# MoE token dispatch: row width, zero-filled row table, clamped gather indices, private scatter rows for empty slots

A Trainium2 kernel in Tile, reviewed for correctness before it was run.

## The reference

~~~python
import numpy as np
import jax
import jax.numpy as jnp
def _softmax(x, axis=-1):
    return jax.nn.softmax(x, axis=axis)
def _gelu(x):
    return jax.nn.gelu(x, approximate=True)
def _silu(x):
    return jax.nn.silu(x)
def _sigmoid(x):
    return jax.nn.sigmoid(x)
def _layernorm(x, axis=-1, eps=1e-5):
    m = jnp.mean(x, axis=axis, keepdims=True)
    v = jnp.var(x, axis=axis, keepdims=True)
    return (x - m) / jnp.sqrt(v + eps)
def _scatter_add(tgt, idx, src, axis=0):
    return tgt.at[idx].add(src)
def _segment_sum(src, seg, n):
    return jax.ops.segment_sum(src, seg, n)
kernel_name = 'mk_adj_ffn_d2_adj_256_bab71f'
def setup_inputs(seed: int = 0):
    np.random.seed(seed)
    _w = jnp.asarray
    def _rec_inputs():
        import jax
        import jax.numpy as jnp
        _gk = jax.random.key(seed)
        x = -0.0005207 + 1.001 * jax.random.normal(jax.random.fold_in(_gk, 1), (2708, 256), jnp.float32)
        _w = (1.0 + jnp.arange(2708, dtype=jnp.float32)) ** -0.5
        _w = _w / _w.mean()
        _pij = jnp.clip(0.00590842 * _w[:, None] * _w[None, :], 0.0, 1.0)
        _a = jax.random.uniform(jax.random.fold_in(_gk, 2), (2708, 2708)) < _pij
        adj = _a.astype(jnp.int32)
        return x, adj
    x, adj = _rec_inputs()
    def _L0_gnn_setup():
        import jax, jax.numpy as jnp
        import numpy as np
        NEG_INF = -9000000000000000.0
        key = jax.random.key(seed)
        k1, k2, k3, k4 = jax.random.split(key, 4)
        N, F_IN, F_OUT = (8192, 256, 256)
        x = jax.random.normal(k1, (N, F_IN), dtype=jnp.float32)
        adj = jax.random.randint(k2, (N, N), 0, 2, dtype=jnp.int32)
        W = jax.random.normal(k3, (F_OUT, F_IN), dtype=jnp.float32) * (1.0 / np.sqrt(F_IN))
        a = jax.random.normal(k4, (2 * F_OUT,), dtype=jnp.float32) * (1.0 / np.sqrt(2 * F_OUT))
        return {'x': x, 'adj': adj, 'W': W, 'a': a}
    _L0_gnn_all = _L0_gnn_setup()
    _L0_gnn_in = {k: v for k, v in _L0_gnn_all.items() if k in ('W', 'a', )}
    del _L0_gnn_all
    def _L0_ffn_setup():
        import jax, jax.numpy as jnp
        import numpy as np
        TOP_K = 2
        key = jax.random.key(seed)
        ks = jax.random.split(key, 4)
        B, L, D, H, E = (8, 4096, 256, 1024, 8)
        s = 0.02
        return {'x': jax.random.normal(ks[0], (B, L, D), jnp.float32), 'Wg': jax.random.normal(ks[1], (D, E), jnp.float32) * s, 'bg': jnp.zeros((E,), jnp.float32), 'W1': jax.random.normal(ks[2], (E, D, H), jnp.float32) * s, 'b1': jnp.zeros((E, H), jnp.float32), 'W2': jax.random.normal(ks[3], (E, H, D), jnp.float32) * s, 'b2': jnp.zeros((E, D), jnp.float32)}
    _L0_ffn_all = _L0_ffn_setup()
    _L0_ffn_in = {k: v for k, v in _L0_ffn_all.items() if k in ('Wg', 'bg', 'W1', 'b1', 'W2', 'b2', )}
    del _L0_ffn_all
    def _L1_gnn_setup():
        import jax, jax.numpy as jnp
        import numpy as np
        MIN_NORM = 1e-15
        EPS = 1e-07
        MASK_FILL = -9000000000000000.0
        def logmap0(x, c):
            K = 1.0 / c
            sqrtK = K ** 0.5
            y = x[:, 1:]
            y_norm = jnp.clip(jnp.linalg.norm(y, axis=-1, keepdims=True), MIN_NORM)
            theta = jnp.clip(x[:, :1] / sqrtK, 1.0 + EPS)
            res = sqrtK * jnp.arccosh(theta) * y / y_norm
            return jnp.concatenate([jnp.zeros_like(x[:, :1]), res], axis=1)
        def proj(x, c):
            K = 1.0 / c
            y = x[:, 1:]
            x0 = jnp.sqrt(K + jnp.sum(y * y, axis=-1, keepdims=True))
            return jnp.concatenate([x0, y], axis=1)
        def expmap0(u, c):
            K = 1.0 / c
            sqrtK = K ** 0.5
            x = u[:, 1:]
            x_norm = jnp.clip(jnp.linalg.norm(x, axis=-1, keepdims=True), MIN_NORM)
            theta = x_norm / sqrtK
            res = jnp.concatenate([sqrtK * jnp.cosh(theta), sqrtK * jnp.sinh(theta) * x / x_norm], axis=1)
            return proj(res, c)
        key = jax.random.key(seed)
        k1, k2, k3, k4, k5 = jax.random.split(key, 5)
        N, D_in, D_out = (8192, 256, 256)
        x = jax.random.normal(k1, (N, D_in), dtype=jnp.float32)
        adj = jax.random.randint(k2, (N, N), 0, 2, dtype=jnp.int32)
        W_gcn = jax.random.normal(k3, (D_in - 1, D_out - 1), dtype=jnp.float32)
        std_w = 1.414 * (2.0 / (D_out + D_out)) ** 0.5
        W_att = jax.random.normal(k4, (D_out, D_out), dtype=jnp.float32) * std_w
        std_a = 1.414 * (2.0 / (2 * D_out + 1)) ** 0.5
        a_att = jax.random.normal(k5, (2 * D_out, 1), dtype=jnp.float32) * std_a
        return {'x': x, 'adj': adj, 'k': 1, 'W_gcn': W_gcn, 'W_att': W_att, 'a_att': a_att}
    _L1_gnn_all = _L1_gnn_setup()
    _L1_gnn_in = {k: v for k, v in _L1_gnn_all.items() if k in ('W_gcn', 'W_att', 'a_att', )}
    del _L1_gnn_all
    def _L1_ffn_setup():
        import jax, jax.numpy as jnp
        import numpy as np
        B, S, H, F, E, K = (8, 4096, 256, 512, 16, 2)
        EPS = 1e-05
        key = jax.random.key(seed)
        ks = jax.random.split(key, 9)
        sc = 0.02
        return {'x': jax.random.normal(ks[0], (B, S, H), dtype=jnp.float32), 'gate_w': jax.random.normal(ks[1], (H, E), dtype=jnp.float32) * sc, 'gate_b': jnp.zeros((E,), dtype=jnp.float32), 'w1': jax.random.normal(ks[2], (E, H, F), dtype=jnp.float32) * sc, 'b1': jnp.zeros((E, F), dtype=jnp.float32), 'w2': jax.random.normal(ks[3], (E, F, H), dtype=jnp.float32) * sc, 'b2': jnp.zeros((E, H), dtype=jnp.float32), 'gamma': jnp.ones((H,), dtype=jnp.float32), 'beta': jnp.zeros((H,), dtype=jnp.float32)}
    _L1_ffn_all = _L1_ffn_setup()
    _L1_ffn_in = {k: v for k, v in _L1_ffn_all.items() if k in ('gate_w', 'gate_b', 'w1', 'b1', 'w2', 'b2', 'gamma', 'beta', )}
    del _L1_ffn_all
    return {
        "x": x,
        "adj": adj,
        "L0_gnn_W": _L0_gnn_in["W"],
        "L0_gnn_a": _L0_gnn_in["a"],
        "L0_ffn_Wg": _L0_ffn_in["Wg"],
        "L0_ffn_bg": _L0_ffn_in["bg"],
        "L0_ffn_W1": _L0_ffn_in["W1"],
        "L0_ffn_b1": _L0_ffn_in["b1"],
        "L0_ffn_W2": _L0_ffn_in["W2"],
        "L0_ffn_b2": _L0_ffn_in["b2"],
        "L1_gnn_W_gcn": _L1_gnn_in["W_gcn"],
        "L1_gnn_W_att": _L1_gnn_in["W_att"],
        "L1_gnn_a_att": _L1_gnn_in["a_att"],
        "L1_ffn_gate_w": _L1_ffn_in["gate_w"],
        "L1_ffn_gate_b": _L1_ffn_in["gate_b"],
        "L1_ffn_w1": _L1_ffn_in["w1"],
        "L1_ffn_b1": _L1_ffn_in["b1"],
        "L1_ffn_w2": _L1_ffn_in["w2"],
        "L1_ffn_b2": _L1_ffn_in["b2"],
        "L1_ffn_gamma": _L1_ffn_in["gamma"],
        "L1_ffn_beta": _L1_ffn_in["beta"],
    }
def reference(x, adj, L0_gnn_W, L0_gnn_a, L0_ffn_Wg, L0_ffn_bg, L0_ffn_W1, L0_ffn_b1, L0_ffn_W2, L0_ffn_b2, L1_gnn_W_gcn, L1_gnn_W_att, L1_gnn_a_att, L1_ffn_gate_w, L1_ffn_gate_b, L1_ffn_w1, L1_ffn_b1, L1_ffn_w2, L1_ffn_b2, L1_ffn_gamma, L1_ffn_beta):
    import jax
    import jax.numpy as jnp
    def _L0_gnn_ref(x, adj, W, a):
        import jax, jax.numpy as jnp
        import numpy as np
        NEG_INF = -9000000000000000.0
        h = x @ W.T
        F_OUT = h.shape[1]
        a1, a2 = (a[:F_OUT], a[F_OUT:])
        s_i = h @ a1
        s_j = h @ a2
        e = jax.nn.leaky_relu(s_i[:, None] + s_j[None, :], negative_slope=0.2)
        att = jnp.where(adj > 0, e, jnp.asarray(NEG_INF, dtype=e.dtype))
        att = jax.nn.softmax(att, axis=1)
        h_prime = att @ h
        return h_prime
    def _L0_ffn_ref(x, Wg, bg, W1, b1, W2, b2):
        import jax, jax.numpy as jnp
        import numpy as np
        TOP_K = 2
        B, L, D = x.shape
        E = W1.shape[0]
        xf = x.reshape(-1, D)
        gate_logits = xf @ Wg + bg
        top_w, top_i = jax.lax.top_k(gate_logits, TOP_K)
        top_w = jax.nn.softmax(top_w, axis=-1)
        w_dense = jnp.sum(jax.nn.one_hot(top_i, E, dtype=xf.dtype) * top_w[..., None], axis=1)
        out = jnp.zeros_like(xf)
        for e in range(E):
            h = jax.nn.gelu(xf @ W1[e] + b1[e], approximate=False)
            out = out + w_dense[:, e:e + 1] * (h @ W2[e] + b2[e])
        return out.reshape(B, L, D)
    def _L1_gnn_ref(x, adj, k, W_gcn, W_att, a_att):
        import jax, jax.numpy as jnp
        import numpy as np
        MIN_NORM = 1e-15
        EPS = 1e-07
        MASK_FILL = -9000000000000000.0
        def logmap0(x, c):
            K = 1.0 / c
            sqrtK = K ** 0.5
            y = x[:, 1:]
            y_norm = jnp.clip(jnp.linalg.norm(y, axis=-1, keepdims=True), MIN_NORM)
            theta = jnp.clip(x[:, :1] / sqrtK, 1.0 + EPS)
            res = sqrtK * jnp.arccosh(theta) * y / y_norm
            return jnp.concatenate([jnp.zeros_like(x[:, :1]), res], axis=1)
        def proj(x, c):
            K = 1.0 / c
            y = x[:, 1:]
            x0 = jnp.sqrt(K + jnp.sum(y * y, axis=-1, keepdims=True))
            return jnp.concatenate([x0, y], axis=1)
        def expmap0(u, c):
            K = 1.0 / c
            sqrtK = K ** 0.5
            x = u[:, 1:]
            x_norm = jnp.clip(jnp.linalg.norm(x, axis=-1, keepdims=True), MIN_NORM)
            theta = x_norm / sqrtK
            res = jnp.concatenate([sqrtK * jnp.cosh(theta), sqrtK * jnp.sinh(theta) * x / x_norm], axis=1)
            return proj(res, c)
        c = float(k)
        N = x.shape[0]
        logx = logmap0(x, c)
        Wx = logx[:, 1:] @ W_gcn
        tmp = jnp.concatenate([jnp.zeros((N, 1), x.dtype), Wx], axis=1)
        fun7 = proj(expmap0(tmp, c), c)
        h_in = logmap0(fun7, c)
        h = h_in @ W_att
        F_ = h.shape[1]
        e = h @ a_att[:F_] + (h @ a_att[F_:]).T
        att = jnp.where(adj > 0, e, MASK_FILL)
        att = jax.nn.softmax(att, axis=1)
        h_prime = att @ h
        emb = jax.nn.elu(h_prime)
        emb = proj(emb, c)
        out = expmap0(jax.nn.sigmoid(logmap0(emb, c)), c)
        return out
    def _L1_ffn_ref(x, gate_w, gate_b, w1, b1, w2, b2, gamma, beta):
        import jax, jax.numpy as jnp
        import numpy as np
        B, S, H, F, E, K = (8, 4096, 256, 512, 16, 2)
        EPS = 1e-05
        gate_logits = x @ gate_w + gate_b
        topk_vals, topk_idx = jax.lax.top_k(gate_logits, K)
        topk_w = jax.nn.softmax(topk_vals, axis=-1)
        h = jax.nn.relu(jnp.einsum('bsh,ehf->bsef', x, w1) + b1)
        expert_out = jnp.einsum('bsef,efh->bseh', h, w2) + b2
        sel = jnp.take_along_axis(expert_out, topk_idx[:, :, :, None], axis=2)
        moe = jnp.sum(topk_w[..., None] * sel, axis=2)
        y = x + moe
        mu = jnp.mean(y, axis=-1, keepdims=True)
        var = jnp.var(y, axis=-1, keepdims=True)
        return (y - mu) / jnp.sqrt(var + EPS) * gamma + beta
    x = x + _L0_gnn_ref(_layernorm(x, axis=-1), adj, L0_gnn_W, L0_gnn_a)
    x = x + _L0_ffn_ref((_layernorm(x, axis=-1))[None], L0_ffn_Wg, L0_ffn_bg, L0_ffn_W1, L0_ffn_b1, L0_ffn_W2, L0_ffn_b2)[0]
    x = x + _L1_gnn_ref(_layernorm(x, axis=-1), adj, 1, L1_gnn_W_gcn, L1_gnn_W_att, L1_gnn_a_att)
    x = x + _L1_ffn_ref((_layernorm(x, axis=-1))[None], L1_ffn_gate_w, L1_ffn_gate_b, L1_ffn_w1, L1_ffn_b1, L1_ffn_w2, L1_ffn_b2, L1_ffn_gamma, L1_ffn_beta)[0]
    return x
~~~

## The kernel before

This version read memory that it had not written, or went out of bounds:

~~~text
RuntimeError: Attempt to read data for sbuf tensor xr_967 (id: 202) accessed memory that's partially uninitialized
~~~

Parts that the change does not touch are left out, as marked.

~~~python
import math
from contextlib import ExitStack
import concourse.bass as bass
import concourse.tile as tile
from concourse import mybir
from concourse.masks import make_identity
from concourse._compat import with_exitstack
F32 = mybir.dt.float32
F32R = mybir.dt.float32r
F8 = mybir.dt.float8e4
BF16 = mybir.dt.bfloat16
ET = mybir.EngineType
LANDED = mybir.DependencyInfo(mybir.DependencyClass.Sync, mybir.DependencyReason.DATA)
I32 = mybir.dt.int32
U8 = mybir.dt.uint8
AF = mybir.ActivationFunctionType
OP = mybir.AluOpType
AX = mybir.AxisListType
PSUM = bass.MemoryType.PSUM
DRAM = bass.MemoryType.DRAM
P = 128
LN_EPS = 1e-5
TINY = 2.0 ** -100
MIN_NORM = 1e-15
THETA_EPS = 2.0 ** -23
# ... lines 26 to 51 left out
):
    nc = tc.nc
    ctx.enter_context(tc.manual_schedule(engines={ET.PE, ET.Activation, ET.DVE, ET.SP}))
    N, D = x.shape
    DC = D // P
    T = -(-N // P)
    TF = N // P
    TAIL = N - TF * P
    assert D == 256 and 0 < TAIL < P and T == TF + 1
    tiles = [(t, P if t < TF else TAIL) for t in range(T)]
    pairs = [tiles[k:k + 2] for k in range(0, T, 2)]
    RW = D + 16
    def pipeline(items, *steps):
        for n in range(len(items) + len(steps) - 1):
            for k in reversed(range(len(steps))):
                if 0 <= n - k < len(items):
                    steps[k](items[n - k])
    W = T * P
    const = ctx.enter_context(tc.tile_pool(name="const", bufs=1))
    big = ctx.enter_context(tc.tile_pool(name="big", bufs=1))
    row = ctx.enter_context(tc.tile_pool(name="row", bufs=2))
    stage = {}
    def psum_stage(**tags):
# ... lines 75 to 78 left out
        stage["pool"] = stage["scope"].enter_context(
            tc.tile_pool(name=f"psum{stage['n']}", bufs=1, space=PSUM))
        stage["tags"] = tags
    ctx.callback(lambda: stage["scope"].close())
    def ps_tile(name, tag, dtype=F32):
        return stage["pool"].tile([P, 2048 // mybir.dt.size(dtype)], dtype, name=name, tag=tag,
# ... lines 85 to 89 left out
    def row_tile(name, bufs=3):
        return row.tile([P, D], F32, name=name, tag=name, bufs=bufs)
    psum_stage(wide=2, mt=2, acc=4)
    sm = ctx.enter_context(tc.tile_pool(name="scalars", bufs=1))
    def broadcast_rows(name, src, offset, n, queue=nc.gpsimd, pool=const):
        tl = pool.tile([P, n], F32, name=name)
# ... lines 96 to 99 left out
    def rows_in_chunks(name, src, pool=const, queue=nc.gpsimd):
        tl = pool.tile([P, DC, src.shape[1]], F32, name=name)
        queue.dma_start(tl, src.rearrange("(c p) f -> p c f", p=P))
        return tl
    x_all = big.tile([P, T, D], F32, name="x_all")
    def load_x(t0, t1):
        nc.sync.dma_start(
            x_all[:, t0:t1, :], x[t0 * P:t1 * P, :].rearrange("(t p) d -> p t d", p=P)
        )
    mask_scope = ExitStack()
    mask_t = mask_scope.enter_context(tc.tile_pool(name="mask", bufs=1)).tile(
        [P, T, W], F8, name="mask_t")
    a0_scope = ExitStack()
    a0_pool = a0_scope.enter_context(tc.tile_pool(name="a0", bufs=1))
    rows_ad = {}
    def load_adj(i, r):
        ad = a0_pool.tile([P, N], I32, name="ad", bufs=2)
        nc.sync.dma_start(ad[:r], adj[i * P:i * P + r, :])
        rows_ad[i] = ad
    w0_rows = rows_in_chunks("w0_rows", L0_gnn_W, a0_pool, nc.sync)
    load_x(0, 4)
    a0 = [broadcast_rows(f"a0_{k}", L0_gnn_a, k * D, D, nc.sync, a0_pool) for k in range(2)]
    load_x(4, 10)
    load_adj(*tiles[0])
    load_x(10, 16)
    load_adj(*tiles[1])
    load_x(16, TF)
    nc.sync.dma_start(x_all[:TAIL, TF, :], x[TF * P:N, :])
    ident = const.tile([P, P], F32, name="ident")
    make_identity(nc, ident)
    ident_bf = const.tile([P, P], BF16, name="ident_bf")
    nc.gpsimd.tensor_copy(ident_bf, ident)
    minus_one = const.tile([P, 1], F32, name="minus_one")
    nc.gpsimd.memset(minus_one, -1.0)
    eps = const.tile([P, 1], F32, name="eps")
# ... lines 135 to 137 left out
    w0_t = a0_pool.tile([P, DC, D + 3], F32, name="w0_t")
# ... lines 139 to 145 left out
    def score_weights():
        raw = a0_pool.tile([P, DC, 2], F32, name="raw")
# ... lines 148 to 153 left out
        for k, (which, coef) in enumerate(((1, 0.2), (1, 0.8), (0, 0.8))):
            nc.scalar.activation(w0_t[:, :, D + k], raw[:, :, which], AF.Copy, scale=coef)
    wg0 = rows_in_chunks("wg0", L0_ffn_Wg)
    wg1 = rows_in_chunks("wg1", L1_ffn_gate_w)
    E0, E1 = L0_ffn_Wg.shape[1], L1_ffn_gate_w.shape[1]
    bg0 = broadcast_rows("bg0", L0_ffn_bg, 0, E0)
    bg1 = broadcast_rows("bg1", L1_ffn_gate_b, 0, E1)
    b1_1 = const.tile([E1, L1_ffn_b1.shape[1]], F32, name="b1_1")
    nc.gpsimd.dma_start(b1_1, L1_ffn_b1)
    rank = {}
    for E in (E0, E1):
        rank[E] = const.tile([P, E], F32, name=f"rank{E}")
# ... lines 166 to 168 left out
    def stat(dtype=F32):
        count[0] += 1
        return sm.tile([P, T], dtype, name=f"stat{count[0]}", tag="stat", bufs=32)
    def kept(name, fill=None, cols=T):
        tl = sm.tile([P, cols], F32, name=name)
# ... lines 174 to 176 left out
    def keep(name, a):
        tl = kept(name)
        nc.vector.tensor_copy(tl, a)
        return tl
    def ts(a, s1, op0, s2=None, op1=None):
        o = stat()
        if op1 is None:
# ... lines 184 to 203 left out
    def at_least(a, v):
        o = stat(dtype=U8)
        nc.vector.tensor_scalar(o, a, v, None, op0=OP.is_ge)
        return o
    def sqrt(v):
# ... lines 209 to 215 left out
    def arccosh1p(d):
        dm = ts(d, 1e15, OP.min)
        s = tt(sqrt(tt(ts(dm, 2.0, OP.add), dm, OP.mult)), d, OP.max)
        u = tt(s, d, OP.add)
        z = tt(u, recip(ts(u, 2.0, OP.add)), OP.mult)
        z2 = tt(z, z, OP.mult)
        small = tt(z, series(z2, [2.0 / (2 * k + 1) for k in range(6)]), OP.mult)
        large = ts(act(ts(u, 0.25, OP.mult, 0.25, OP.add), AF.Ln), 2.0 * math.log(2.0), OP.add)
        return where(at_least(u, 0.5), large, small)
    def sinh(a):
        c = ts(a, 1.0, OP.min)
        c2 = tt(c, c, OP.mult)
        small = tt(c, series(c2, [1.0 / math.factorial(2 * k + 1) for k in range(5)]), OP.mult)
        e = act(a, AF.Exp)
        large = ts(tt(e, recip(e), OP.subtract), 0.5, OP.mult)
        return where(at_least(a, 1.0), large, small)
    def norm(sq):
        return sqrt(ts(sq, MIN_NORM * MIN_NORM, OP.max))
    def time_coordinate(n):
        m = ts(n, 1e15, OP.min)
        return tt(sqrt(ts(tt(m, m, OP.mult), 1.0, OP.add)), n, OP.max)
    def arccosh_of_projected(n):
# ... lines 238 to 243 left out
    def ln_head(ln, src, group):
        mv, rstd = ln
        for t, r in group:
            st = row.tile([P, 6], F32, name="bn")
            nc.vector.bn_stats(st[:r], src(t, r))
            nc.vector.bn_aggr(mv[:r, t, :], st[:r])
        lo, n = group[0][0], len(group)
        nc.scalar.activation(rstd[:, lo:lo + n], mv[:, lo:lo + n, 1], AF.Sqrt, bias=eps)
    def ln_tail(ln, group):
        mv, rstd = ln
        lo, n = group[0][0], len(group)
        q, w = stat()[:, :n], stat()[:, :n]
        nc.vector.reciprocal(q, rstd[:, lo:lo + n])
# ... lines 257 to 261 left out
    def ln_apply(dst, src, ln, t, r):
        mv, rstd = ln
        nc.vector.tensor_scalar(dst, src, mv[:r, t, 0:1], rstd[:r, t:t + 1],
                                op0=OP.subtract, op1=OP.mult)
    def x_tile(t, r):
        return x_all[:r, t, :]
# ... lines 268 to 277 left out
    dram = ctx.enter_context(tc.tile_pool(name="dram", bufs=1, space=DRAM))
    w1x = const.tile([P, DC, 2 * D], F32, name="w1x")
    tri = const.tile([P, P], BF16, name="tri")
    nc.gpsimd.memset(tri, 1.0)
    nc.gpsimd.affine_select(out=tri, in_=tri, pattern=[[1, P]], compare_op=OP.is_gt,
                            fill=0.0, base=0, channel_multiplier=-1)
    ones_bf = const.tile([P, P], BF16, name="ones_bf")
    nc.gpsimd.memset(ones_bf, 1.0)
    iota_p = const.tile([P, P], F32, name="iota_p")
    nc.gpsimd.iota(iota_p, pattern=[[1, P]], base=0, channel_multiplier=0,
                   allow_small_or_imprecise_dtypes=True)
    valid = const.tile([P, T], F32, name="valid")
    nc.gpsimd.memset(valid, 1.0)
    nc.gpsimd.affine_select(out=valid, in_=valid, pattern=[[-P, T]], compare_op=OP.is_gt,
                            fill=0.0, base=N, channel_multiplier=-1)
    slots = const.tile([P, P], F32, name="slots")
    nc.gpsimd.iota(slots, pattern=[[P, P]], base=0, channel_multiplier=1,
                   allow_small_or_imprecise_dtypes=True)
    LIMIT = W
    class Router:
        def __init__(self, layer, E, blocks, w_gate, b_gate):
            self.w_gate, self.b_gate, self.E = w_gate, b_gate, E
            self.rows_d = dram.tile([E * LIMIT + blocks * P, RW], F32, name=f"rows_d{layer}")
            self.logits = sm.tile([P, T, E], F32, name=f"logits{layer}")
            nc.gpsimd.memset(self.logits, 0.0)
            self.hot = sm.tile([P, T, 2, E], BF16, name=f"hot{layer}")
            self.top = [kept(f"top{layer}_{k}") for k in range(2)]
            self.place = sm.tile([P, T, 2], I32, name=f"place{layer}")
            self.first = sm.tile([P, T, 2], F32, name=f"first{layer}")
            nc.gpsimd.iota(self.first[:, :, 0], pattern=[[2 * P, T]], base=0,
                           channel_multiplier=2, allow_small_or_imprecise_dtypes=True)
            self.count = sm.tile([P, E], F32, name=f"count{layer}")
            self.base = sm.tile([P, E], F32, name=f"base{layer}")
            for tl in (self.count, self.base):
                nc.gpsimd.iota(tl, pattern=[[LIMIT, E]], base=0, channel_multiplier=0,
                               allow_small_or_imprecise_dtypes=True)
            self.xt, self.ps, self.rows, self.moves = {}, {}, {}, []
        def turn(self, t, r, xr):
            self.rows[t] = xr
            self.xt[t] = turn_rows(xr[:r, :D], r)
        def evict(self, t, r):
            xt = row.tile([P, DC, P], F32, name="xt", bufs=3)
            nc.scalar.copy(xt[:, :, :r], self.xt[t])
            self.xt[t] = xt
        def gate(self, pair):
            ps = ps_wide("gate_ps")[:, :2 * self.E].rearrange("p (t e) -> p t e", e=self.E)
            for q, (t, r) in enumerate(pair):
                project(ps[:r, q], self.xt.pop(t), self.w_gate, r)
            self.ps[pair[0][0]] = ps
        def take(self, pair):
            ps = self.ps.pop(pair[0][0])
            for q, (t, r) in enumerate(pair):
                nc.vector.tensor_tensor(self.logits[:r, t, :], ps[:r, q], self.b_gate[:r], OP.add)
        def pick(self, pair):
            E, lo, n = self.E, pair[0][0], len(pair)
            hi = lo + n
            order = rank[E].unsqueeze(1).to_broadcast([P, n, E])
            seen = self.logits[:, lo:hi]
            for k in range(2):
                m = self.top[k]
                nc.vector.tensor_reduce(m[:, lo:hi], seen, AX.X, OP.max)
                at = row.tile([P, n, E], F32, name="at", tag=f"at{E}", bufs=2)
# ... lines 340 to 342 left out
                first = (self.first[:, lo:hi, 1] if k == 0
                         else row.tile([P, n], F32, name="first"))
# ... lines 345 to 347 left out
                nc.vector.tensor_tensor(self.hot[:, lo:hi, k], order,
                                        first.unsqueeze(2).to_broadcast([P, n, E]), OP.is_equal)
                if k == 0:
                    rest = row.tile([P, n, E], F32, name="rest", tag=f"rest{E}", bufs=2)
# ... lines 352 to 354 left out
            both = row.tile([P, n, E], BF16, name="both", tag=f"both{E}", bufs=2)
            nc.gpsimd.tensor_tensor(both, self.hot[:, lo:hi, 0], self.hot[:, lo:hi, 1], OP.add)
            self.both = both
            for t, r in pair:
                nc.gpsimd.tensor_copy(self.rows[t][:r, D:D + 2], self.first[:r, t])
        def rank(self, pair):
            E, lo, n = self.E, pair[0][0], len(pair)
            hi = lo + n
            bank = ps_wide("rank_ps")
# ... lines 364 to 369 left out
        def number(self, pair):
            E, lo, n = self.E, pair[0][0], len(pair)
            hi = lo + n
            ps, sums = self.ps.pop(lo)
            at = row.tile([P, n, 2, E], F32, name="before", tag=f"before{E}", bufs=2)
            for q in range(n):
                nc.vector.tensor_tensor(at[:, q], ps[:, q],
                                        self.count.unsqueeze(1).to_broadcast([P, 2, E]), OP.add)
                nc.vector.tensor_tensor(self.count, self.count, sums[:, q], OP.add)
            nc.vector.tensor_tensor(at, at, self.hot[:, lo:hi], OP.mult)
            with nc.allow_low_precision(reason="whole numbers below 2 ** 24"):
                nc.vector.tensor_reduce(self.place[:, lo:hi], at, AX.X, OP.add)
            for t, r in pair:
                for k in range(2):
                    ins = nc.gpsimd.indirect_dma_start(
                        out=self.rows_d[:, :], in_=self.rows[t][:r], in_offset=None,
                        out_offset=bass.IndirectOffsetOnAxis(ap=self.place[:r, t, k:k + 1],
                                                             axis=0))
                    for other in self.moves:
                        tc.declare_no_dep(ins.ins, other, reason="rows of different pairs")
                    self.moves.append(ins.ins)
                del self.rows[t]
    def blocks_of(E):
        return (2 * N - E) // P + E
    def experts(layer, router, b1_rows, w1, w2, b2, func, acc_all, early, aside, ready, after):
        E, _, F = w1.shape
        FC = F // P
        NB = blocks_of(E)
        scope = ExitStack()
        plan = scope.enter_context(tc.tile_pool(name=f"plan{layer}", bufs=1))
        pool = scope.enter_context(tc.tile_pool(name=f"experts{layer}", bufs=3))
        early(pool)
        gates_scope = ExitStack()
        gates = gates_scope.enter_context(tc.tile_pool(name=f"gates{layer}", bufs=1))
        rows_d, hot = router.rows_d, router.hot
        outs_d = dram.tile([2 * N + P, D], F32, name=f"outs_d{layer}")
        iota_b = iota_p[:, :NB]
        def small(name, n=E, dtype=F32, pool=gates):
            return pool.tile([P, n], dtype, name=f"{name}{layer}")
        have, need_i, need = small("have"), small("need_i", dtype=I32), small("need")
        nc.vector.tensor_tensor(have, router.count, router.base, OP.subtract)
        nc.vector.tensor_scalar(need_i, have, P - 1.0, None, op0=OP.add)
        nc.vector.tensor_scalar(need_i, need_i, 7, None, op0=OP.arith_shift_right)
        nc.vector.tensor_copy(need, need_i)
        last, start = small("last"), small("start")
        nc.vector.tensor_tensor_scan(last, need, need, 0.0, op0=OP.add, op1=OP.bypass)
        beyond = gates.tile([P, NB, E], F32, name=f"beyond{layer}")
        terms = gates.tile([P, NB, E], F32, name=f"terms{layer}")
        nc.vector.tensor_tensor(beyond, iota_b.unsqueeze(2).to_broadcast([P, NB, E]),
                                last.unsqueeze(1).to_broadcast([P, NB, E]), OP.is_ge)
        def passed(dst, steps):
            nc.vector.tensor_tensor(terms, beyond, steps.unsqueeze(1).to_broadcast([P, NB, E]),
                                    OP.mult)
            nc.vector.tensor_reduce(dst, terms, AX.X, OP.add)
        whose_f, whose = small("whose_f", NB), small("whose", NB, I32, plan)
        nc.vector.tensor_reduce(whose_f, beyond, AX.X, OP.add)
        nc.vector.tensor_scalar(whose, whose_f, E - 1.0, None, op0=OP.min)
        jump, row_f, comes = small("jump"), small("row_f", NB), small("comes", NB, I32, plan)
        nc.vector.tensor_scalar(jump, need, -float(P), float(LIMIT), op0=OP.mult, op1=OP.add)
        passed(row_f, jump)
        nc.vector.tensor_tensor(comes, row_f, slots[:, :NB], OP.add)
        before_load = []
        def load(b):
            e = nc.values_load(whose[0:1, b:b + 1], engines=[ET.SP], min_val=0, max_val=E - 1)
            w1_b = pool.tile([P, DC, F], F32, name="w1_b")
            nc.sync.dma_start(w1_b, w1[bass.ds(e, 1)].rearrange("o (c p) f -> p (o c) f", p=P))
            w2_b = pool.tile([P, FC, D], F32, name="w2_b")
            nc.sync.dma_start(w2_b, w2[bass.ds(e, 1)].rearrange("o (c p) d -> p (o c) d", p=P))
            xg = pool.tile([P, RW], F32, name="xg", bufs=4)
            ins = nc.gpsimd.indirect_dma_start(
                out=xg, out_offset=None, in_=rows_d[:, :],
                in_offset=bass.IndirectOffsetOnAxis(ap=comes[:, b:b + 1], axis=0))
            for other in router.moves:
                tc.add_manual_dep(ins.ins, other.name, LANDED, reason="any pair's row")
            return w1_b, w2_b, xg
        held = [load(b) for b in range(2)]
        nc.vector.tensor_tensor(start, last, need, OP.subtract)
        col = gates.tile([E, 2], F32, name=f"col{layer}")
        junk = gates.tile([E, E], F32, name=f"diag{layer}")
        for k, v in enumerate((start, last)):
            nc.vector.scalar_tensor_tensor(junk, v[:E], 1.0, ident[:E, :E], op0=OP.mult,
                                           op1=OP.mult, accum_out=col[:, k:k + 1])
        under = gates.tile([E, NB], F32, name=f"under{layer}")
        of_block = gates.tile([E, NB], F32, name=f"of_block{layer}")
        nc.vector.tensor_scalar(under, iota_p[:E, :NB], col[:, 1:2], None, op0=OP.is_lt)
        nc.vector.scalar_tensor_tensor(of_block, iota_p[:E, :NB], col[:, 0:1], under,
                                       op0=OP.is_ge, op1=OP.mult)
        bias = plan.tile([P, FC, NB], F32, name=f"bias{layer}")
        for f in range(FC):
            ps = ps_wide("bias_ps")
            nc.tensor.matmul(ps[:, :NB], b1_rows[:, f * P:(f + 1) * P], of_block,
                             start=True, stop=True)
            nc.scalar.copy(bias[:, f, :], ps[:, :NB])
        e2 = act(tt(router.top[1], router.top[0], OP.subtract), AF.Exp)
        w_first = keep(f"wf{layer}", recip(ts(e2, 1.0, OP.add)))
        w_second = keep(f"ws{layer}", tt(e2, w_first, OP.mult))
        wts = plan.tile([P, T, E], F32, name=f"wts{layer}")
        late_w = gates.tile([P, T, E], F32, name=f"late_w{layer}")
        def per_token(v):
            return v.unsqueeze(2).to_broadcast([P, T, E])
        nc.gpsimd.tensor_tensor(wts, hot[:, :, 0], per_token(w_first), OP.mult)
        nc.gpsimd.tensor_tensor(late_w, hot[:, :, 1], per_token(w_second), OP.mult)
        nc.gpsimd.tensor_tensor(wts, wts, late_w, OP.add)
        end, step_e = small("end"), small("step_e")
        bound, full = small("bound", NB), small("full", NB, U8, plan)
        mine = small("mine", NB, F32, plan)
        goes = small("goes", NB, I32, plan)
        nc.vector.scalar_tensor_tensor(end, start, float(P), have, op0=OP.mult, op1=OP.add)
        nc.vector.tensor_scalar(step_e, end, -1.0, None, op0=OP.mult)
        nc.vector.tensor_tensor(step_e[:, :E - 1], end[:, 1:], end[:, :E - 1], OP.subtract)
        passed(bound, step_e)
        nc.vector.scalar_tensor_tensor(full, bound, end[:, 0:1], slots[:, :NB],
                                       op0=OP.add, op1=OP.is_gt)
        nc.vector.tensor_scalar(mine, whose_f, -1.0, float(E), op0=OP.mult, op1=OP.add)
        nc.gpsimd.iota(goes, pattern=[[0, NB]], base=2 * N, channel_multiplier=1)
        gates_scope.close()
        wt_ps, wt_sb = {}, {}
        def b2_turn(t, r):
            wt_ps[t] = ps_wide("wt_ps")
            nc.tensor.transpose(wt_ps[t][:E, :r], wts[:r, t, :], ident[:r, :r])
        def b2_evict(t, r):
            wt_sb[t] = row.tile([E, P], F32, name=f"wt{layer}")
            nc.scalar.copy(wt_sb[t][:, :r], wt_ps.pop(t)[:E, :r])
        def b2_add(t, r):
# ... lines 494 to 496 left out
        def turn(xg):
            xt = pool.tile([P, DC, P], F32, name="xg_t", bufs=2)
            transpose_rows(xt, xg[:, :D], P)
            return xt
        def hidden(b, w1_b, xt):
            ht = pool.tile([P, FC, P], F32, name="ht", bufs=2)
            for f in range(FC):
                ps = ps_wide("hid_ps")
                for c in range(DC):
                    nc.tensor.matmul(ps[:, :P], w1_b[:, c, f * P:(f + 1) * P], xt[:, c, :],
                                     start=(c == 0), stop=(c == DC - 1))
                nc.scalar.activation(ht[:, f, :], ps[:, :P], func, bias=bias[:, f, b:b + 1])
            return ht
        scatters = []
        def outputs(b, w2_b, xg, ht):
            goal = pool.tile([P, 1], I32, name="goal", bufs=3)
            nc.vector.scalar_tensor_tensor(goal, xg[:, D + 1:D + 2], mine[:, b:b + 1],
                                           xg[:, D:D + 1], op0=OP.not_equal, op1=OP.add)
            nc.vector.copy_predicated(goes[:, b:b + 1], full[:, b:b + 1], goal)
            ps = ps_acc("out_ps")
            for f in range(FC):
                nc.tensor.matmul(ps[:, :D], ht[:, f, :], w2_b[:, f, :],
                                 start=(f == 0), stop=(f == FC - 1))
            yo = pool.tile([P, D], F32, name="yo", bufs=3)
            nc.vector.tensor_copy(yo, ps[:, :D])
            ins = nc.gpsimd.indirect_dma_start(
                out=outs_d[:, :], in_=yo, in_offset=None,
                out_offset=bass.IndirectOffsetOnAxis(ap=goes[:, b:b + 1], axis=0))
            for other in scatters:
                tc.declare_no_dep(ins.ins, other, reason="rows of different slots")
            scatters.append(ins.ins)
        aside()
        xts, late = {0: turn(held[0][2])}, None
        for b in range(NB):
            if b + 2 < NB:
                held.append(load(b + 2))
            w1_b, w2_b, xg = held.pop(0)
            ht = hidden(b, w1_b, xts.pop(b))
            if b + 1 < NB:
                xts[b + 1] = turn(held[0][2])
            if late is not None:
                outputs(*late)
            late = (b, w2_b, xg, ht)
# ... lines 540 to 548 left out
        pool = pool_scope.enter_context(tc.tile_pool(name=f"combine{layer}", bufs=1))
        twos = {}
        def fetch(pair):
            for t, r in pair:
                two = pool.tile([P, 2, D], F32, name="two", bufs=6)
                ins = nc.sync.dma_start(two[:r], outs_d[2 * t * P:2 * (t * P + r), :].rearrange(
                    "(p k) d -> p k d", k=2))
                for other in scatters:
                    tc.add_manual_dep(ins.ins, other.name, LANDED, reason="any slot's row")
                twos[t] = two
        def combine(pair):
            for k, wk in enumerate((w_first, w_second)):
                for t, r in pair:
                    nc.vector.scalar_tensor_tensor(
                        acc_all[:r, t, :], twos[t][:r, k, :], wk[:r, t:t + 1], acc_all[:r, t, :],
                        op0=OP.mult, op1=OP.add)
        pipeline(pairs, fetch, lambda pair: None, combine, *after)
        pool_scope.close()
    router0 = Router(0, E0, blocks_of(E0), wg0, bg0)
    ln_a0, ln_f0 = ln_new("a0"), ln_new("f0")
    g_all = a0_pool.tile([P, T, D + 3], F32, name="g_all0")
    e_bc = a0_pool.tile([P, W], F32, name="e_bc")
    x_sum = a0_pool.tile([P, DC, T], F32, name="x_sum")
    nc.gpsimd.memset(g_all[:, TF, D:], 0.0)
    nc.gpsimd.memset(g_all[:, TF, D:D + 1], TINY)
    KT = TAIL + 1
    xts, accs, zs, mbs, mts = {}, {}, {}, {}, {}
    def front_rows(t, r):
        xn = row_tile("xn", 4)
        ln_apply(xn[:r], x_tile(t, r), ln_a0, t, r)
        xts[t] = row.tile([P, DC, P], F32, name="xt", bufs=3)
# ... lines 580 to 582 left out
    def front_project(t, r):
        ps = ps_wide("h_ps")
        project(ps[:r, :D + 3], xts.pop(t), w0_t, r)
        if r < P:
            total = row.tile([P, DC], F32, name="x_total")
            nc.vector.tensor_reduce(total, x_sum, AX.X, OP.add)
            mean = ps_wide("mean_ps")
            for c in range(DC):
                nc.tensor.matmul(mean[:32, :D], total[:, c:c + 1].to_broadcast([P, 32]),
                                 w0_t[:, c, :D], start=(c == 0), stop=(c == DC - 1))
            nc.scalar.activation(g_all[:32, t, :D], mean[:32, :D], AF.Copy, scale=TINY / N)
        nc.scalar.activation(g_all[:r, t, D:], ps[:r, D:D + 3], AF.Exp)
        nc.scalar.activation(g_all[:r, t, :D], ps[:r, :D], AF.Copy, scale=g_all[:r, t, D:D + 1])
    def front_spread(pair):
        ps = ps_wide("e_ps")
        for k, (t, r) in enumerate(pair):
            nc.tensor.transpose(ps[:, k * P:k * P + r],
                                g_all[:r, t, D + 2:D + 3].to_broadcast([r, P]), ident[:r, :r])
        lo = pair[0][0] * P
        n = (len(pair) - 1) * P + pair[-1][1]
        nc.vector.tensor_copy(e_bc[:, lo:lo + n], ps[:, :n])
    def mask_row(i, r):
        mb = a0_pool.tile([P, N], BF16, name="mb", bufs=2)
        nc.vector.tensor_scalar(mb[:r], rows_ad.pop(i)[:r], 0.0, None, op0=OP.is_gt)
        mbs[i] = mb
        if i + 2 < T:
            load_adj(*tiles[i + 2])
    def mask_turn(i, r, part):
        ps = ps_tile("mt_ps", "mt", BF16).rearrange("p (c n) -> p c n", n=P)
        for k, (c, w) in enumerate(tiles[8 * part:8 * part + 8]):
            nc.tensor.transpose(ps[:w, k, :r], mbs[i][:r, c * P:c * P + w], ident_bf[:r, :r])
        mts[i, part] = ps
    def mask_keep(i, r, part):
        ps, cs = mts.pop((i, part)), tiles[8 * part:8 * part + 8]
        full = sum(w == P for _, w in cs)
        lo = cs[0][0]
        nc.scalar.copy(mask_t[:, lo:lo + full, i * P:i * P + r], ps[:, :full, :r],
                       saturate=False)
        if full < len(cs):
            nc.scalar.copy(mask_t[:TAIL, TF, i * P:i * P + r], ps[:TAIL, full, :r], saturate=False)
    def weigh(pair, j):
        k = P if j < TF else KT
        lo, n = pair[0][0] * P, (len(pair) - 1) * P + pair[-1][1]
        zr = a0_pool.tile([P, 2 * P], F32, name="zr", bufs=3)
        nc.scalar.activation(zr[:k, :n], e_bc[:k, lo:lo + n], AF.Relu, bias=minus_one[:k],
                             scale=g_all[:k, j, D + 1:D + 2])
        z = a0_pool.tile([P, 2 * P], F32, name="z", bufs=6)
# ... lines 630 to 640 left out
    def close0(pair):
        for i, r in pair:
            ps = accs.pop(i)
            ri = row.tile([P, 1], F32, name="rinv")
# ... lines 645 to 648 left out
    def turn0(t, r):
        xr = a0_pool.tile([P, RW], F32, name="xr", bufs=4)
        ln_apply(xr[:r, :D], x_tile(t, r), ln_f0, t, r)
        router0.turn(t, r, xr)
    LAG, FRONT = 4, 8
    agenda = {}
    def plan_at(step, work, *args):
        agenda.setdefault(step, []).append(lambda: work(*args))
    def plan_mask(first, every, lag, step, i, r):
        plan_at(step, mask_row, i, r)
# ... lines 659 to 661 left out
    def plan_close(step, pair):
        steps = [(0, close0, pair), (2, lambda p: ln_tail(ln_f0, p), pair)]
        for q, tl in enumerate(pair):
            steps += [(3 + q, lambda p: turn0(*p), tl),
                      (4 + q + LAG, lambda p: router0.evict(*p), tl)]
        steps += [(7 + LAG, router0.gate, pair), (8 + 2 * LAG, router0.take, pair),
                  (8 + 2 * LAG, router0.pick, pair), (12 + 2 * LAG, router0.rank, pair),
                  (12 + 3 * LAG, router0.number, pair)]
        for at, work, what in steps:
            if step is None:
                work(what)
            else:
                plan_at(step + at, work, what)
    for k in range(1, len(pairs)):
        for q, tl in enumerate(pairs[k]):
            plan_mask(2, 3, LAG, FRONT + T * (k - 1) + 10 * q, *tl)
        plan_close(FRONT + T * k + LAG, pairs[k - 1])
    for q in range(2):
        plan_mask(1, 1, 1, 2 + 3 * q, *tiles[q])
    starts = {0: tiles[0:4], 3: tiles[4:10], 9: tiles[10:16], 15: tiles[16:]}
    late = []
    for step in range(FRONT + T * len(pairs)):
        t = step
        if t < T + 2:
# ... lines 686 to 698 left out
        if 4 <= t <= T + 2 and t % 2 == 0:
            front_spread(pairs[t // 2 - 2])
        if step >= FRONT:
            k, j = divmod(step - FRONT, T)
# ... lines 703 to 719 left out
    l0_pool = l0_scope.enter_context(tc.tile_pool(name="l0", bufs=1))
    b2_0 = l0_pool.tile([E0, D], F32, name="b2_0")
    nc.sync.dma_start(b2_0, L0_ffn_b2)
    b1_0 = l0_pool.tile([E0, L0_ffn_b1.shape[1]], F32, name="b1_0")
    nc.sync.dma_start(b1_0, L0_ffn_b1)
    l1 = {}
    def load_weights(pool):
        room = pool.tile([P, DC, 1024], F32, name="w1_b").rearrange("p c f -> p (c f)")
# ... lines 728 to 756 left out
    def ready1():
        l0_scope.close()
        h_all = mask_scope.enter_context(tc.tile_pool(name="h1", bufs=1)).tile(
# ... lines 760 to 771 left out
    def columns1(pair):
        for t, r in pair:
            ps, xn = xts[t]
            xts[t] = row.tile([P, DC, P], F32, name="xt", bufs=3)
# ... lines 776 to 783 left out
    def keep1(pair):
        for t, r in pair:
# ... lines 786 to 789 left out
            nc.vector.tensor_copy(l1["h_all"][:r, t, :], ps[:r, D - 1:])
    experts(0, router0, b1_0, L0_ffn_W1, L0_ffn_W2, b2_0, AF.Gelu, x_all, load_weights,
            combine_weights, ready1, (head1, rows1, columns1, keep1))
    h_all = l1["h_all"]
    theta1 = ts(c0, 1.0, OP.subtract, THETA_EPS, OP.max)
    y_n = keep("y_n", norm(y_sq))
    f = keep("f", tt(arccosh1p(theta1), recip(y_n), OP.mult))
# ... lines 797 to 805 left out
    att = att_scope.enter_context(tc.tile_pool(name="att1", bufs=1))
    halves = [att.tile([P, T, D + 2], F32R, name=f"half{k}") for k in range(2)]
    zeros = att.tile([P, T], F32, name="zeros")
# ... lines 809 to 813 left out
    nc.vector.tensor_tensor(halves[1][:, :, D], p_all, halves[0][:, :, D].bitcast(F32),
                            OP.subtract)
    nc.vector.tensor_copy(halves[0][:32, TF, D:D + 1], tiny[:32, :1])
    nc.vector.tensor_copy(halves[1][:32, TF, D:D + 1], zeros[:32, :1])
    nc.vector.tensor_copy(halves[0][:TAIL, TF, D:D + 1], p_all[:TAIL, TF:T])
    nc.vector.tensor_tensor(halves[1][:TAIL, TF, D:D + 1], p_all[:TAIL, TF:T],
                            halves[0][:TAIL, TF, D:D + 1].bitcast(F32), OP.subtract)
    def split(t, r, src, by):
        nc.scalar.activation(halves[0][:r, t, :D], src, AF.Copy, scale=by)
        nc.vector.scalar_tensor_tensor(halves[1][:r, t, :D], src, by,
                                       halves[0][:r, t, :D].bitcast(F32),
                                       op0=OP.mult, op1=OP.subtract)
    mean = ps_wide("mean_ps")
    for t, r in tiles:
        nc.tensor.matmul(mean[:32, :D], scale[:r, t:t + 1].to_broadcast([r, 32]),
                         h_all[:r, t, :D], start=(t == 0), stop=(t == TF))
    wide_masks = {}
    HALF = T // 2
    def widen(i, part):
        m = att.tile([P, HALF, P], F32R, name="wide_mask", bufs=4)
        nc.scalar.copy(m, mask_t[:, part * HALF:(part + 1) * HALF, i * P:(i + 1) * P])
        wide_masks[i, part] = m
    def sum_up(i, j):
        k = P if j < TF else KT
        if j == 0:
            accs[i] = ps_acc("att_ps")
# ... lines 840 to 845 left out
    def finish1(t, r):
        ps = accs.pop(t)
        ri = row.tile([P, 1], F32, name="rinv")
        nc.vector.reciprocal(ri[:r], ps[:r, D:D + 1])
        hp, lo, den = row_tile("xn", 4), row_tile("lo", 2), row_tile("junk", 2)
        nc.vector.tensor_scalar(hp[:r], ps[:r, :D], ri[:r], None, op0=OP.mult)
        nc.vector.tensor_scalar(lo[:r], hp[:r], 0.0, None, op0=OP.min)
        nc.scalar.activation(lo[:r], lo[:r], AF.Tanh, scale=0.5)
        nc.vector.tensor_scalar(den[:r], lo[:r], -1.0, 1.0, op0=OP.mult, op1=OP.add)
# ... lines 855 to 860 left out
    FIRST = 2
# ... lines 862 to 899 left out
        nc.vector.tensor_tensor(x_all[:r, t, 0:1], x_all[:r, t, 0:1], x0[:r, t:t + 1], OP.add)
    mask_scope.close()
    y_pool = ctx.enter_context(tc.tile_pool(name="y", bufs=1))
    y_rows = y_pool.tile([P, T, RW], F32, name="y_all")
    y_all = y_rows[:, :, :D]
    b2_1 = y_pool.tile([E1, D], F32, name="b2_1")
    nc.gpsimd.dma_start(b2_1, L1_ffn_b2)
    gamma = broadcast_rows("gamma", L1_ffn_gamma, 0, D, pool=y_pool)
    beta = broadcast_rows("beta", L1_ffn_beta, 0, D, pool=y_pool)
    router1 = Router(1, E1, blocks_of(E1), wg1, bg1)
    ln_f1, ln_y = ln_new("f1"), ln_new("y")
    def rows2(pair):
        ln_tail(ln_f1, pair)
        for t, r in pair:
            ln_apply(y_all[:r, t, :], x_tile(t, r), ln_f1, t, r)
            router1.turn(t, r, y_rows[:, t, :])
    def gate2(pair):
        for tl in pair:
            router1.evict(*tl)
        router1.gate(pair)
    def pick2(pair):
        router1.take(pair)
        router1.pick(pair)
    pipeline(pairs, lambda p: ln_head(ln_f1, x_tile, p), rows2, gate2, pick2, router1.rank,
             router1.number)
    def finish(pair):
        ln_tail(ln_y, pair)
        for t, r in pair:
# ... lines 928 to 931 left out
            nc.vector.tensor_tensor(o[:r], o[:r], x_all[:r, t, :], OP.add)
            nc.sync.dma_start(out[t * P:t * P + r, :], o[:r])
    experts(1, router1, b1_1, L1_ffn_w1, L1_ffn_w2, b2_1, AF.Relu, y_all, lambda pool: None,
            lambda: None, lambda: None,
            (lambda p: ln_head(ln_y, lambda t, r: y_all[:r, t, :], p), finish))
_INS = [
# ... lines 938 to 942 left out
def kernel(**inputs):
# ... lines 944 to 950 left out
    for name in _INS:
        a = _np.ascontiguousarray(_np.asarray(inputs[name]))
        arrays[f"in_{name}_dram"] = a
        args.append(nc.dram_tensor(f"in_{name}_dram", a.shape, _mybir.dt.from_np(a.dtype),
                                   kind="ExternalInput").ap())
    args.append(nc.dram_tensor("out_0_dram", inputs["x"].shape, _mybir.dt.float32,
# ... lines 957 to 962 left out
~~~

## The change

The dispatch rows shrink to the 256 features plus the two words that carry a token's output row and first expert, so that every column of a scattered row is written. The DRAM row table gets one more region and is zeroed by DMAs spread over the adjacency loads in layer 0, and issued early in attention for layer 1, so that no gather meets unwritten memory. Gather indices are clamped to an expert's last used row. Empty slots scatter to rows of their own past the real outputs, so scatters of different blocks never meet.

~~~diff
--- before.py
+++ after.py
@@ -59,9 +59,9 @@
     TAIL = N - TF * P
     assert D == 256 and 0 < TAIL < P and T == TF + 1
     tiles = [(t, P if t < TF else TAIL) for t in range(T)]
     pairs = [tiles[k:k + 2] for k in range(0, T, 2)]
-    RW = D + 16
+    RW = D + 2
     def pipeline(items, *steps):
         for n in range(len(items) + len(steps) - 1):
             for k in reversed(range(len(steps))):
                 if 0 <= n - k < len(items):
@@ -289,16 +289,18 @@
     valid = const.tile([P, T], F32, name="valid")
     nc.gpsimd.memset(valid, 1.0)
     nc.gpsimd.affine_select(out=valid, in_=valid, pattern=[[-P, T]], compare_op=OP.is_gt,
                             fill=0.0, base=N, channel_multiplier=-1)
-    slots = const.tile([P, P], F32, name="slots")
-    nc.gpsimd.iota(slots, pattern=[[P, P]], base=0, channel_multiplier=1,
+    slots = const.tile([P, 64], F32, name="slots")
+    nc.gpsimd.iota(slots, pattern=[[P, 64]], base=0, channel_multiplier=1,
                    allow_small_or_imprecise_dtypes=True)
     LIMIT = W
+    nobody = const.tile([P, RW], F32, name="nobody")
+    nc.gpsimd.memset(nobody, 0.0)
     class Router:
-        def __init__(self, layer, E, blocks, w_gate, b_gate):
+        def __init__(self, layer, E, w_gate, b_gate):
             self.w_gate, self.b_gate, self.E = w_gate, b_gate, E
-            self.rows_d = dram.tile([E * LIMIT + blocks * P, RW], F32, name=f"rows_d{layer}")
+            self.rows_d = dram.tile([(E + 1) * LIMIT, RW], F32, name=f"rows_d{layer}")
             self.logits = sm.tile([P, T, E], F32, name=f"logits{layer}")
             nc.gpsimd.memset(self.logits, 0.0)
             self.hot = sm.tile([P, T, 2, E], BF16, name=f"hot{layer}")
             self.top = [kept(f"top{layer}_{k}") for k in range(2)]
@@ -310,9 +312,17 @@
             self.base = sm.tile([P, E], F32, name=f"base{layer}")
             for tl in (self.count, self.base):
                 nc.gpsimd.iota(tl, pattern=[[LIMIT, E]], base=0, channel_multiplier=0,
                                allow_small_or_imprecise_dtypes=True)
-            self.xt, self.ps, self.rows, self.moves = {}, {}, {}, []
+            self.xt, self.ps, self.rows, self.moves, self.fills = {}, {}, {}, [], []
+        def clear(self, k):
+            view = self.rows_d.rearrange("(e t p) d -> t p e d", e=self.E + 1, p=P)
+            for t in range(2 * k, 2 * k + 2):
+                ins = nc.sync.dma_start(
+                    view[t], nobody.unsqueeze(1).to_broadcast([P, self.E + 1, RW]))
+                for other in self.moves:
+                    tc.declare_no_dep(ins.ins, other, reason="a pair's tokens do not come that far")
+                self.fills.append(ins.ins)
         def turn(self, t, r, xr):
             self.rows[t] = xr
             self.xt[t] = turn_rows(xr[:r, :D], r)
         def evict(self, t, r):
@@ -401,9 +411,9 @@
         early(pool)
         gates_scope = ExitStack()
         gates = gates_scope.enter_context(tc.tile_pool(name=f"gates{layer}", bufs=1))
         rows_d, hot = router.rows_d, router.hot
-        outs_d = dram.tile([2 * N + P, D], F32, name=f"outs_d{layer}")
+        outs_d = dram.tile([2 * N + NB * P, D], F32, name=f"outs_d{layer}")
         iota_b = iota_p[:, :NB]
         def small(name, n=E, dtype=F32, pool=gates):
             return pool.tile([P, n], dtype, name=f"{name}{layer}")
         have, need_i, need = small("have"), small("need_i", dtype=I32), small("need")
@@ -423,13 +433,21 @@
             nc.vector.tensor_reduce(dst, terms, AX.X, OP.add)
         whose_f, whose = small("whose_f", NB), small("whose", NB, I32, plan)
         nc.vector.tensor_reduce(whose_f, beyond, AX.X, OP.add)
         nc.vector.tensor_scalar(whose, whose_f, E - 1.0, None, op0=OP.min)
-        jump, row_f, comes = small("jump"), small("row_f", NB), small("comes", NB, I32, plan)
+        jump, step_e, end = small("jump"), small("step_e"), small("end", 1)
+        row_f, bound = small("row_f", NB), small("bound", NB)
+        comes, inside = small("comes", NB, I32, plan), small("inside", NB)
         nc.vector.tensor_scalar(jump, need, -float(P), float(LIMIT), op0=OP.mult, op1=OP.add)
+        nc.gpsimd.memset(step_e, 2.0 ** 22)
+        nc.gpsimd.tensor_tensor(step_e[:, :E - 1], router.count[:, 1:], router.count[:, :E - 1],
+                                OP.subtract)
+        nc.gpsimd.tensor_scalar(end, router.count[:, 0:1], -1.0, None, op0=OP.add)
         passed(row_f, jump)
-        nc.vector.tensor_tensor(comes, row_f, slots[:, :NB], OP.add)
-        before_load = []
+        passed(bound, step_e)
+        nc.vector.tensor_tensor(row_f, row_f, slots[:, :NB], OP.add)
+        nc.vector.scalar_tensor_tensor(comes, bound, end, row_f, op0=OP.add, op1=OP.min)
+        nc.vector.scalar_tensor_tensor(inside, bound, end, row_f, op0=OP.add, op1=OP.is_ge)
         def load(b):
             e = nc.values_load(whose[0:1, b:b + 1], engines=[ET.SP], min_val=0, max_val=E - 1)
             w1_b = pool.tile([P, DC, F], F32, name="w1_b")
             nc.sync.dma_start(w1_b, w1[bass.ds(e, 1)].rearrange("o (c p) f -> p (o c) f", p=P))
@@ -438,9 +456,9 @@
             xg = pool.tile([P, RW], F32, name="xg", bufs=4)
             ins = nc.gpsimd.indirect_dma_start(
                 out=xg, out_offset=None, in_=rows_d[:, :],
                 in_offset=bass.IndirectOffsetOnAxis(ap=comes[:, b:b + 1], axis=0))
-            for other in router.moves:
+            for other in router.moves + router.fills:
                 tc.add_manual_dep(ins.ins, other.name, LANDED, reason="any pair's row")
             return w1_b, w2_b, xg
         held = [load(b) for b in range(2)]
         nc.vector.tensor_tensor(start, last, need, OP.subtract)
@@ -469,20 +487,14 @@
             return v.unsqueeze(2).to_broadcast([P, T, E])
         nc.gpsimd.tensor_tensor(wts, hot[:, :, 0], per_token(w_first), OP.mult)
         nc.gpsimd.tensor_tensor(late_w, hot[:, :, 1], per_token(w_second), OP.mult)
         nc.gpsimd.tensor_tensor(wts, wts, late_w, OP.add)
-        end, step_e = small("end"), small("step_e")
-        bound, full = small("bound", NB), small("full", NB, U8, plan)
+        full = small("full", NB, U8, plan)
+        nc.vector.scalar_tensor_tensor(full, whose_f, E - 0.5, inside, op0=OP.is_lt, op1=OP.mult)
         mine = small("mine", NB, F32, plan)
         goes = small("goes", NB, I32, plan)
-        nc.vector.scalar_tensor_tensor(end, start, float(P), have, op0=OP.mult, op1=OP.add)
-        nc.vector.tensor_scalar(step_e, end, -1.0, None, op0=OP.mult)
-        nc.vector.tensor_tensor(step_e[:, :E - 1], end[:, 1:], end[:, :E - 1], OP.subtract)
-        passed(bound, step_e)
-        nc.vector.scalar_tensor_tensor(full, bound, end[:, 0:1], slots[:, :NB],
-                                       op0=OP.add, op1=OP.is_gt)
         nc.vector.tensor_scalar(mine, whose_f, -1.0, float(E), op0=OP.mult, op1=OP.add)
-        nc.gpsimd.iota(goes, pattern=[[0, NB]], base=2 * N, channel_multiplier=1)
+        nc.gpsimd.iota(goes, pattern=[[P, NB]], base=2 * N, channel_multiplier=1)
         gates_scope.close()
         wt_ps, wt_sb = {}, {}
         def b2_turn(t, r):
             wt_ps[t] = ps_wide("wt_ps")
@@ -563,9 +575,9 @@
                         acc_all[:r, t, :], twos[t][:r, k, :], wk[:r, t:t + 1], acc_all[:r, t, :],
                         op0=OP.mult, op1=OP.add)
         pipeline(pairs, fetch, lambda pair: None, combine, *after)
         pool_scope.close()
-    router0 = Router(0, E0, blocks_of(E0), wg0, bg0)
+    router0, router1 = Router(0, E0, wg0, bg0), Router(1, E1, wg1, bg1)
     ln_a0, ln_f0 = ln_new("a0"), ln_new("f0")
     g_all = a0_pool.tile([P, T, D + 3], F32, name="g_all0")
     e_bc = a0_pool.tile([P, W], F32, name="e_bc")
     x_sum = a0_pool.tile([P, DC, T], F32, name="x_sum")
@@ -606,8 +618,10 @@
         nc.vector.tensor_scalar(mb[:r], rows_ad.pop(i)[:r], 0.0, None, op0=OP.is_gt)
         mbs[i] = mb
         if i + 2 < T:
             load_adj(*tiles[i + 2])
+        if i < len(pairs):
+            router0.clear(i)
     def mask_turn(i, r, part):
         ps = ps_tile("mt_ps", "mt", BF16).rearrange("p (c n) -> p c n", n=P)
         for k, (c, w) in enumerate(tiles[8 * part:8 * part + 8]):
             nc.tensor.transpose(ps[:w, k, :r], mbs[i][:r, c * P:c * P + w], ident_bf[:r, :r])
@@ -826,8 +840,10 @@
     mean = ps_wide("mean_ps")
     for t, r in tiles:
         nc.tensor.matmul(mean[:32, :D], scale[:r, t:t + 1].to_broadcast([r, 32]),
                          h_all[:r, t, :D], start=(t == 0), stop=(t == TF))
+    for k in range(len(pairs)):
+        router1.clear(k)
     wide_masks = {}
     HALF = T // 2
     def widen(i, part):
         m = att.tile([P, HALF, P], F32R, name="wide_mask", bufs=4)
@@ -905,9 +921,8 @@
     b2_1 = y_pool.tile([E1, D], F32, name="b2_1")
     nc.gpsimd.dma_start(b2_1, L1_ffn_b2)
     gamma = broadcast_rows("gamma", L1_ffn_gamma, 0, D, pool=y_pool)
     beta = broadcast_rows("beta", L1_ffn_beta, 0, D, pool=y_pool)
-    router1 = Router(1, E1, blocks_of(E1), wg1, bg1)
     ln_f1, ln_y = ln_new("f1"), ln_new("y")
     def rows2(pair):
         ln_tail(ln_f1, pair)
         for t, r in pair:
~~~

## The check

The check is the build for the chip, then a run in the instruction-level simulator with its race detector on. The run must end, and the outputs must be finite and agree with the reference within bounds. The ways it can end:

A. it passes
B. a data race: two accesses to the same memory (SBUF, PSUM or DRAM) that nothing orders, a PSUM bank conflict among them
C. a semaphore race: a wait that different increments can meet, or an increment or clear that is not ordered with a wait and can change what the wait sees
D. deadlock or hang: instructions wait on each other for ever, whether the build finds the cycle, the simulator stops, or the run times out
E. NaN or inf turns up in an output or on the way
F. wrong values: finite, but they differ from the reference by more than the check allows
G. a read of memory that was never written or still holds another tile's data, or an access out of bounds
H. the build refuses the kernel: no space, an operand or instruction that the hardware rules do not allow, or a check of the builder such as low-precision accumulation
I. the chip stops the program with an error

## The review, before the run

Constants: N=2708, T=22, TAIL=20, 11 pairs, LIMIT=2816. NB=50 for E=8 and 58 for E=16.

**Unwritten columns.** `RW = D + 2`. `ln_apply(xr[:r, :D], ...)` and `tensor_copy(self.rows[t][:r, D:D + 2], ...)` write all 258 columns that the scatter reads. The same holds for `y_rows`. Closed.

**Unwritten DRAM.** `clear(k)` writes t=2k and 2k+1 for E+1 regions. Eleven calls cover t=0..21, so every row of `rows_d` is written. `outs_d` is fetched only below 2N, and each token supplies both of its rows there. Closed.

**Gather index.**
- For a block of expert e, `row_f + slots` is e·LIMIT+(b−start)·128+p, and `bound + end` is count[e]−1. The `min` therefore stays on a written row.
- Past the last block, the 2^22 step makes the bound huge. The row is then E·LIMIT+(b−last)·128+p, with at most 7 spare blocks (E=8) or 15 (E=16). That is 1920 rows at most, below 2816.
- All values are below 2^24, so fp32 is exact. `slots` has 64 columns, and 58 are needed.

**Scatter index.** `full` is 1 only for a real expert with row ≤ count−1. Other slots keep 2N+128b+p, which is unique and below 2N+NB·128. The old shared spare rows are gone.

**Fills against scatters, layer 0.**
- `clear(i)` runs in `mask_row(i)`, at steps 2, 5, 8, 18, 30, 40, 52, 62, 74, 84, 96. `number` of pair j runs at step 22j+58 for j = 0 to 9.
- Pair 0 (58) follows clears 0–6, pair 1 (80) follows 0–8, and pair 2 (102) follows all.
- A token adds at most one row per expert, so pair j stays below offset 256(j+1). Clears 7–10 start at 1792, while the earlier moves end below 512.
- The `declare_no_dep` of a clear against earlier moves is therefore true of the real addresses.
- A later scatter names `self.rows_d[:, :]`, so it waits for the earlier fills. If the access history drops covered fills, the Pool queue has already waited for them at the previous scatter, provided the Pool order is kept.

**Gather after fills and moves.** `router.moves + router.fills` gets explicit `LANDED` edges. Closed. In layer 1 all fills precede every move.

**SP order.** For its source, a fill waits only for the `nobody` memset on Pool. It uses no rotating slot, so no new cycle appears. At most 128·17 rows over 16 queues is 136 data descriptors per queue, far from the 65,535 limit given in the Trainium skill's "DMA: Bandwidth & Descriptors".

**Expert planning.** `step_e` and `end` are written on Pool and read on DVE as tracked tiles. `whose_f` and `inside` are read before `gates_scope.close()`. `end` is passed as a whole [P,1] tile, as `eps` already is for a bias.

**Numerics.** Empty slots hold a copied token or zeros, both finite. Their results land past 2N and are never read.

**Space.** `nobody` adds 1056 bytes per partition, `slots` gives back 256, and `xr` gives back 128 during attention 0. The visible tiles of that phase already come to roughly 200 KB, against the ≈208 KiB in "SBUF — State Buffer". Router 1's scalars (about 3.4 KB) now live from the start, which costs more only if the pool's space is not fixed for the whole scope. Hidden lines prevent an exact count.

**Least trusted place.** The overlap in time of `clear(7)` to `clear(10)` on SP with indirect scatters on Pool. It is disjoint by address, but a detector that takes the scatter's whole-table pattern as its footprint would report it. The scatters already rely on the same treatment among themselves. Next come the space margin and the dispatch path past the first scatter, which the preceding version never reached.

Chances: A 0.52, B 0.15, C 0.02, D 0.04, E 0.02, F 0.07, G 0.06, H 0.11, I 0.01.

Forecast: A.

## The result

The version passed the check. It also gave the right result on a Trainium2 chip.

## Why

**The earlier fault.** The run before stopped on a partly unwritten read of an `xr` tile. Rows were `D + 16` wide, but only `xr[:r, :D]` and columns `D:D + 2` were written, and the scatter reads `in_=self.rows[t][:r]` at full width. `RW = D + 2` makes the written and read columns the same 258. Any wider `RW` without a write of the extra columns brings that read back.

**Rows the gather reads.** `comes` is `min(bound + end, row_f + slots)`. For a block of expert e, `bound + end` is count[e] − 1, the last row a token was scattered to. A spare block gets the 2^22 step, so its row is E·2816 plus at most 7 × 128 (E=8) or 15 × 128 (E=16) rows. That stays inside region E, the last 2816 rows of the table, which only `clear` writes. All these numbers stay below 2^24.

With the clamp, the zeros in regions 0 to E−1 are not what a gather of an expert's block reads. Whether the simulator would have accepted the gather without them was not run.

**Gather after fills and moves.** `for other in router.moves + router.fills` adds a `LANDED` edge for each DMA, so the gather does not depend on how the access history handled the declared exceptions.

**Fills beside scatters in layer 0.** `clear(i)` for i = 7 to 10 is issued at steps 62, 74, 84 and 96. `number` of pairs 0 and 1 runs at 58 and 80. `declare_no_dep` removes the order between each of these fills and the scatters already in `moves`.

The declaration is true. A token takes at most one row per expert, so pair j stays below offset 256(j+1), while `clear(7)` starts at 1792. In the other direction no exception is declared: a scatter traced later names `self.rows_d[:, :]`, which covers the fills before it. The printed lines do not show whether the access history still holds a fill that an earlier scatter has covered. Had the fills trailed the pairs, a zero fill could have landed on a token's row with nothing to order them (not run).

**Rows the scatter writes.** `goes` starts as `pattern=[[P, NB]], base=2 * N, channel_multiplier=1`, one private row per slot, and `outs_d` has `2 * N + NB * P` rows. This makes `reason="rows of different slots"` true for empty slots too. With the old `[[0, NB]]`, empty slots of different blocks on one partition shared a row while the same declaration dropped their order; that earlier run did not show the outcome.

**The predicate.** `full` needs both factors. In a spare block `bound` is huge, so `inside` is 1 and only `whose_f < E - 0.5` keeps the slot out. Without it, the zero row gives `goal` 0 and 128 lanes would write output row 0. If `end` lacked the −1, the first empty slot of a partly filled last block would count as full. It would read a zero row and write output row 1. Neither was run.

**Not settled.** The pass does not show whether the race detector compares real scattered rows or whole patterns, nor how much SBUF was left. The routing of this run, and so how many spare blocks occurred, is not shown.

## On a chip

The simulator pass leaves open whether the real landing times of DMAs could expose an order the kernel only assumes: the Trainium skill's "DMA: Bandwidth & Descriptors" says DMAs through one engine or queue are not ordered in their writes, and that only the full semaphore count shows the data has landed. By the code, gathers have `LANDED` edges and the orders that `declare_no_dep` drops concern disjoint rows. The right result on the chip agrees with that but does not prove it for every timing.

## The review in hindsight

The forecast was right. The deciding step was working the declared exception out in addresses: "Clears 7–10 start at 1792, while the earlier moves end below 512." It placed each `clear` and each `number` on a step before comparing offsets, which tests the comment in `declare_no_dep` instead of trusting it. The clamp and the private scatter rows were likewise closed with numbers.

There is one real weakness. For fills against later scatters the review fell back on "provided the Pool order is kept" and did not pursue it. The list in `tc.manual_schedule(engines={ET.PE, ET.Activation, ET.DVE, ET.SP})` does not name Pool, so that condition is not closed by a printed line. The result does not show whether it mattered.

"every row of `rows_d` is written" is true, but that sentence alone does not separate the two protections; the lines on the gather index do treat expert blocks and spare blocks apart. The clamp keeps an expert's gathers on scattered rows, and the zeros serve the spare blocks.

## What to carry to other kernels

When a DMA moves a whole row, compare the columns it reads with the columns that are written; padding that the DMA reads and nobody writes is a fault, as the earlier run showed. When a change declares two accesses independent, turn the reason into row ranges and issue steps, and include the empty and padding slots. For padded gathers and scatters, check the last partly filled block and the spare blocks separately, since they may rest on different terms of the predicate.
